# A change to a kernel

A Trainium2 kernel in Tile. Each change is traced through the code before it is run; then its result is given, and at the end why.

## The inputs

The reference program's inputs, by name, type and shape:

~~~text
x: float32 [4096, 64]
adj: float32 [4096, 4096]
L0_gnn_weight: float32 [64, 64]
L0_gnn_bias: float32 [64]
L1_gnn_W: float32 [64, 64]
L1_gnn_b: float32 [64]
L1_gnn_scale: float32 []
L1_gnn_Wq: float32 [64, 64]
L1_gnn_bq: float32 [64]
L1_gnn_scale_q: float32 []
L1_gnn_Wk: float32 [64, 64]
L1_gnn_bk: float32 [64]
L1_gnn_scale_k: float32 []
L1_gnn_att_bias: float32 []
L1_gnn_att_scale: float32 []
L2_gnn_W1: float32 [64, 64]
L2_gnn_wih1: float32 [192, 64]
L2_gnn_whh1: float32 [192, 64]
L2_gnn_bih1: float32 [192]
L2_gnn_bhh1: float32 [192]
L2_gnn_W2: float32 [64, 64]
L2_gnn_wih2: float32 [192, 64]
L2_gnn_whh2: float32 [192, 64]
L2_gnn_bih2: float32 [192]
L2_gnn_bhh2: float32 [192]
L3_gnn_W: float32 [64, 64]
~~~

## The kernel

This version passes the check below. Parts that the changes do not touch are left out, as marked.

~~~python
import math
from contextlib import ExitStack
import concourse.bass as bass
import concourse.tile as tile
from concourse import mybir
from concourse.masks import make_identity
from concourse._compat import with_exitstack
F32 = mybir.dt.float32
BF16 = mybir.dt.bfloat16
I32 = mybir.dt.int32
AF = mybir.ActivationFunctionType
ALU = mybir.AluOpType
AX = mybir.AxisListType
I16 = mybir.dt.int16
F8 = mybir.dt.float8e4
P = 128
D = 64
NH = 2
CW = 512
# ... lines 20 to 22 left out
LN_EPS = 1e-5
# ... lines 24 to 30 left out
def general_kernel(ctx: ExitStack, tc: tile.TileContext, t: dict, out: bass.AP):
    nc = tc.nc
    adjT = t["adjT"]
    N = adjT.shape[0]
    NB = N // P
    HB = NB // NH
    HN = N // NH
    NCH = HN // CW
    const = ctx.enter_context(tc.tile_pool(name="const", bufs=1))
# ... lines 40 to 44 left out
    small = ctx.enter_context(tc.tile_pool(name="small", bufs=16))
    accp = ctx.enter_context(tc.tile_pool(name="acc", bufs=1, space=bass.MemoryType.PSUM))
# ... lines 47 to 62 left out
    X = []
# ... lines 64 to 71 left out
    b0 = load("b0", [D, 1], t["L0_b"])
# ... lines 73 to 80 left out
    w3 = load("w3", [D, D], t["L3_w"])
# ... lines 82 to 96 left out
    after = const.tile([P, P], F32, name="after")
    nc.vector.tensor_scalar(after, diff, 0.0, None, op0=ALU.is_gt)
    tri = const.tile([P, P], BF16, name="tri")
# ... lines 100 to 106 left out
    def stat(name="st"):
        return small.tile([P, HB], F32, tag="st", name=name)
    def rows(s, w=D):
        return bcast(s[:, :, None], [P, HB, w])
    def sumsq(v, w=D):
        sq = nm_tile("sq")
        nc.vector.tensor_tensor(sq[:, :, :w], v, v, ALU.mult)
        s = stat("ss")
        nc.vector.tensor_reduce(s, sq[:, :, :w], AX.X, ALU.add)
        return s
    def recip(v):
        r = stat("rc")
        nc.vector.reciprocal(r, v)
        return r
# ... lines 121 to 124 left out
    def relu_ln(xh, dst):
# ... lines 126 to 128 left out
        xc = nm_tile("xc")
# ... lines 130 to 133 left out
        nc.vector.scalar_tensor_tensor(dst, xc, 0.0, rows(recip(v)), op0=ALU.max, op1=ALU.mult)
# ... lines 135 to 148 left out
    def fm_tile(name="fm", **kw):
        return feat.tile([D + 1, HN], F32, tag=kw.pop("tag", "fm"), name=name, **kw)
    def linear(fm, w, k):
        ps = wkp.tile([P, HB, D], F32, tag="wk", name="ps_l")
# ... lines 153 to 164 left out
    def aggregate(m, lhs, weigh, descending, evac, post):
        pairs = list(range(NB // 2))[::-1] if descending else list(range(NB // 2))
        packed = m == D
        for h in range(NH):
            n_acc = NCH // 2 if packed else NCH
            banks = [accp.tile([P, CW], F32, tag=f"acc{c}", name=f"acc{c}") for c in range(n_acc)]
            if packed:
                accs = [banks[c // 2][(c % 2) * D:(c % 2) * D + D, :] for c in range(NCH)]
            else:
                accs = [bank[:m, :] for bank in banks]
# ... lines 175 to 181 left out
            behind = None
            for i, pair in enumerate(pairs):
# ... lines 184 to 186 left out
                for s in range(NCH // 2):
# ... lines 188 to 190 left out
                    behind = (i, pair, s, rhs)
# ... lines 192 to 199 left out
    def evac_copy(m):
        def evac(h, accs):
            agg[h] = feat.tile([D + 2, HN], F32, tag="agg", name="agg", bufs=2)
            if m == D:
                nc.vector.memset(agg[h][D:D + 1, :], 1.0)
            for c in range(NCH):
                cols = slice(c * CW, (c + 1) * CW)
                if c % 2:
                    nc.vector.tensor_copy(agg[h][:m, cols], accs[c])
                else:
                    nc.scalar.activation(agg[h][:m, cols], accs[c], AF.Copy)
        return evac
    S = {}
    def s_tile(layer, h, w=D):
# ... lines 214 to 218 left out
    def pre0(h):
        hn = nm_tile("h0")
        relu_ln(X[h], hn)
        fm = fm_tile("h0T")
# ... lines 223 to 225 left out
    def weigh0(h, i, pair, s, a):
# ... lines 227 to 229 left out
        cols = slice(s * 1024, (s + 1) * 1024)
        for j in (1, 0):
            first = i == 0 and j == 1
# ... lines 233 to 255 left out
    def post0(h):
        def add(g, n, ps):
            nc.vector.tensor_tensor(X[h][:, g:g + n, :], X[h][:, g:g + n, :], ps, ALU.add)
        to_nm(agg[h], D, D, add)
        pre1(h)
    qT, kT = {}, {}
    def lorentz(fm, w, es, dst, negate_time):
        hs = nm_tile("hs")
        nc.scalar.activation(hs, linear(fm, w, D + 1), AF.Copy)
        tm = stat("tm")
        nc.scalar.activation(tm, hs[:, :, 0], AF.Sigmoid)
        nc.vector.tensor_scalar(tm, tm, es, 1.1, op0=ALU.mult, op1=ALU.add)
        sq = sumsq(hs[:, :, 1:], D - 1)
        nc.vector.tensor_scalar(sq, sq, 1e-8, None, op0=ALU.max)
        r = recip(sq)
        t2 = stat("t2")
        nc.vector.tensor_tensor(t2, tm, tm, ALU.mult)
        nc.vector.scalar_tensor_tensor(t2, t2, -1.0, r, op0=ALU.add, op1=ALU.mult)
        nc.scalar.activation(t2, t2, AF.Sqrt)
        nc.vector.tensor_tensor(dst[:, :, 1:], hs[:, :, 1:], rows(t2, D - 1), ALU.mult)
        nc.vector.tensor_scalar(dst[:, :, 0], tm, -1.0 if negate_time else 1.0, None, op0=ALU.mult)
    def pre1(h):
        hn = nm_tile("h1")
        relu_ln(X[h], hn)
        fm = fm_tile("h1T")
# ... lines 281 to 292 left out
        for g in range(HB // 8):
# ... lines 294 to 296 left out
            cols = slice(g * 1024, (g + 1) * 1024)
            nc.scalar.activation(qT[h][:D, cols], ps[:D, :], AF.Copy)
            nc.vector.tensor_copy(qT[h][D:, cols], ps[:D, :])
    def weigh1(h, i, pair, s, a):
        kb = kT[pair // (HB // 2)][:, (pair % (HB // 2)) * P:(pair % (HB // 2) + 1) * P]
        ws = {}
        for c in (2 * s, 2 * s + 1):
            cols = slice(c * CW, (c + 1) * CW)
# ... lines 305 to 314 left out
    def post1(h):
        sup = nm_tile("sup")
        def take(g, n, ps):
            nc.scalar.activation(sup[:, g:g + n, :], ps, AF.Copy)
        to_nm(agg[h], D, D, take)
        sq = nm_tile("sq1")
        nc.vector.tensor_tensor(sq, sup, sup, ALU.mult)
        s = stat("space")
        nc.vector.tensor_reduce(s, sq[:, :, 1:], AX.X, ALU.add)
        nc.vector.tensor_tensor(s, s, sq[:, :, 0], ALU.subtract)
        abs_at_least(s, 1e-8)
        nc.scalar.activation(s, s, AF.Sqrt)
        nc.vector.tensor_tensor(sup, sup, rows(recip(s)), ALU.mult)
        nc.vector.tensor_tensor(X[h], X[h], sup, ALU.add)
        pre2(h)
    G, GT = {}, {}
    def source2(h, step, g, gT):
        G[step, h], GT[step, h] = g, gT
        to_fm(g, gT)
        nc.vector.tensor_copy(s_tile(2 + step, h), linear(gT, ggc_w[step][0], D))
# ... lines 335 to 338 left out
    def gates(h, step, dst):
        _, wih, whh = ggc_w[step]
        mT, xT, x = agg[h], GT[step, h], G[step, h]
# ... lines 342 to 356 left out
            d = feat.tile([P, 4, D], F32, tag="upd", name="upd", bufs=2)
# ... lines 358 to 361 left out
    def post2a(h):
        g = nm_tile("g1", tag="g1", bufs=2)
        gates(h, 0, g)
        source2(h, 1, g, fm_tile("g1T", tag="kT", bufs=2))
    def post2b(h):
        o = nm_tile("o2")
        gates(h, 1, o)
        nc.vector.tensor_tensor(X[h], X[h], o, ALU.add)
        pre3(h)
    def norm(v):
        s = sumsq(v)
        nc.vector.tensor_scalar(s, s, NORM_EPS2, None, op0=ALU.max)
        nc.scalar.activation(s, s, AF.Sqrt)
        return s
    def artanh(x):
        xc = stat("xc")
        nc.vector.tensor_scalar(xc, x, ARTANH_BOUND, None, op0=ALU.min)
        r = stat("at")
        nc.vector.tensor_scalar(r, xc, -1.0, 1.0, op0=ALU.mult, op1=ALU.add)
        q = recip(r)
        nc.vector.scalar_tensor_tensor(q, xc, 1.0, q, op0=ALU.add, op1=ALU.mult)
        nc.scalar.activation(q, q, AF.Ln)
        nc.vector.tensor_scalar(q, q, 0.5, None, op0=ALU.mult)
        x2 = stat("x2")
        nc.vector.tensor_tensor(x2, xc, xc, ALU.mult)
        p = stat("po")
# ... lines 388 to 390 left out
        nc.vector.scalar_tensor_tensor(p, p, 1.0, xc, op0=ALU.add, op1=ALU.mult)
        low = small.tile([P, HB], I32, tag="low", name="low", bufs=2)
        nc.vector.tensor_scalar(low, xc, 0.25, None, op0=ALU.is_lt)
        nc.vector.copy_predicated(q, low, p)
# ... lines 395 to 399 left out
    def rescale(v, length, n):
        nc.vector.tensor_tensor(length, length, recip(n), ALU.mult)
        nc.vector.tensor_tensor(v, v, rows(length), ALU.mult)
    def pre3(h):
        hn = nm_tile("h3")
        relu_ln(X[h], hn)
        fm = fm_tile("h3T")
        to_fm(hn, fm)
        mx = nm_tile("mx")
        nc.scalar.activation(mx, linear(fm, w3, D), AF.Copy)
        xn = norm(hn)
        mn = norm(mx)
        a = artanh(xn)
        nc.vector.tensor_tensor(a, a, mn, ALU.mult)
        nc.vector.tensor_tensor(a, a, recip(xn), ALU.mult)
        rescale(mx, tanh(a), mn)
        g = sumsq(mx)
        nc.vector.tensor_scalar(g, g, -1.0, 1.0, op0=ALU.mult, op1=ALU.add)
        nc.vector.tensor_scalar(g, g, 1e-15, None, op0=ALU.max)
        g = recip(g)
        nc.vector.tensor_scalar(g, g, 2.0, None, op0=ALU.mult)
        s = s_tile(4, h, D + 2)
        nc.vector.tensor_tensor(s[:, :, :D], mx, rows(g), ALU.mult)
        nc.vector.tensor_scalar(s[:, :, D], g, -1.0, None, op0=ALU.add)
        nc.vector.memset(s[:, :, D + 1], 1.0)
    out_nm = out.rearrange("(b p) d -> p b d", p=P)
    def post3(h):
        v = nm_tile("num")
        den, alpha = stat("den"), stat("alpha")
# ... lines 429 to 433 left out
        sgn = stat("sgn")
# ... lines 435 to 437 left out
        nc.vector.tensor_tensor(v, v, rows(recip(den)), ALU.mult)
        n = norm(v)
# ... lines 440 to 442 left out
        n = norm(v)
# ... lines 444 to 446 left out
        n = norm(v)
        rescale(v, artanh(n), n)
        nc.vector.tensor_scalar(v, v, 0.0, None, op0=ALU.max)
        n = norm(v)
        u = stat("u")
        nc.vector.tensor_copy(u, n)
        rescale(v, tanh(u), n)
        nc.vector.tensor_tensor(X[h], X[h], v, ALU.add)
        nc.sync.dma_start(out_nm[:, h * HB:(h + 1) * HB, :], X[h])
    for h in range(NH):
        pre0(h)
    aggregate(D, lhs_of(0), weigh0, True, evac0, post0)
    aggregate(D, lhs_of(1), weigh1, False, evac_copy(D), post1)
    aggregate(D, lhs_of(2), plain, False, evac_copy(D), post2a)
    aggregate(D, lhs_of(3), plain, False, evac_copy(D), post2b)
    aggregate(D + 2, lhs_of(4), plain, False, evac_copy(D + 2), post3)
NQ = 4
QB = 8
CB = 4
W0 = float(2.0 ** 27)
class Layout:
    def __init__(self):
        self.n = 0
        self.at = {}
        for name, width in (("w0", 2 * D), ("w1", 2 * D), ("wkq", 4 * D), ("gw1", 2 * D), ("gw2", 2 * D),
                            ("w3", 2 * D), ("b1", D), ("bkq", 2 * D), ("b0", 1), ("gb1", 6), ("gb2", 6),
                            ("scales", 5), ("g1", 8 * D), ("g2", 8 * D)):
            self.at[name] = slice(self.n, self.n + width)
            self.n += width
# ... lines 476 to 490 stand in the diff
@with_exitstack
def fast_kernel(ctx: ExitStack, tc: tile.TileContext, t: dict, out: bass.AP, flag: bass.AP):
    nc = tc.nc
    adjT = t["adjT"]
    N = adjT.shape[0]
    NB = N // P
    L = Layout()
    const = ctx.enter_context(tc.tile_pool(name="fconst", bufs=1))
# ... lines 499 to 505 stand in the diff
        return psp.tile([P, CW], F32, tag="one", name=name, bufs=4)
    def two(name):
        return psp.tile([P, 2 * CW], F32, tag="two", name=name, bufs=2)
    def bank(kind, name):
# ... lines 510 to 517 stand in the diff
    W = const.tile([P, L.at["scales"].stop], F32, name="W")
    x_nm = t["x"].rearrange("(b p) d -> p b d", p=P)
    xq = {}
    def load_x(q):
        xq[q] = b2(f"x{q}")
        nc.scalar.dma_start(xq[q], x_nm[:, q * QB:(q + 1) * QB, :])
    load_x(NQ - 1)
    S_.dma_start(W, t["consts"][:, :L.at["scales"].stop])
    for q in range(NQ - 1)[::-1]:
        load_x(q)
    def w(name, a=0, b=None):
        s = L.at[name]
        return W[:, s.start + a:s.stop if b is None else s.start + b]
# ... lines 531 to 533 left out
    G_.iota(diff, pattern=[[-1, P]], base=0, channel_multiplier=1, allow_small_or_imprecise_dtypes=True)
    after = b2("after", (P, P))
    V.tensor_scalar(after, diff, 0.0, None, op0=ALU.is_gt)
    tri = const.tile([P, P], BF16, name="ftri")
    V.scalar_tensor_tensor(tri, ident, -MAX_NEIGH, after, op0=ALU.mult, op1=ALU.add)
    upd = const.tile([P, P], BF16, name="fupd")
    V.tensor_scalar(upd, tri, -1.0, 1.0, op0=ALU.mult, op1=ALU.add)
    both = const.tile([P, D], F32, name="both")
    V.tensor_tensor(both, ident[:, :D], ident[:, D:], ALU.add)
    es = const.tile([P, 3], F32, name="es")
    S_.activation(es, w("scales", 0, 3), AF.Exp)
    att_mul = const.tile([P, 1], F32, name="fatt_mul")
    V.reciprocal(att_mul, w("scales", 4, 5))
    V.tensor_scalar(att_mul, att_mul, 2.0, None, op0=ALU.mult)
    att_add = const.tile([P, 1], F32, name="fatt_add")
    V.tensor_tensor(att_add, att_mul, w("scales", 3, 4), ALU.add)
    gate_b = const.tile([P, 4], F32, name="gate_b")
    for i in (1, 2):
        V.tensor_tensor(gate_b[:, 2 * i - 2:2 * i], w(f"gb{i}", 0, 2), w(f"gb{i}", 3, 5), ALU.add)
# ... lines 553 to 614 stand in the diff
        return HM[layer, q], LO[layer, q]
    def blocks(v):
        return v.rearrange("p (b d) -> p b d", d=D)
    def add_hm(acc, layer, b, c, rhs, first):
        o = like(acc[c], rhs)
        mm(o, HM[layer, b // QB][:, b % QB, :], rhs, start=first, stop=False)
    def add_lo(acc, layer, b, c, rhs, last):
        o = like(acc[c], rhs)[c * D:(c + 1) * D]
        mm(o, LO[layer, b // QB][:, b % QB, :], rhs, start=False, stop=last)
    def evac(acc, bias=None):
        a = [b2(f"agg{c}", (P, CW)) for c in (0, 1)]
        if bias is None:
            S_.activation(a[0], acc[0], AF.Copy)
            V.tensor_copy(a[1], acc[1])
# ... lines 629 to 643 stand in the diff
        yield from relu_ln(xq[q], h)
        fm = b2("h0T", (P, CW))
        yield from transpose4(h, 1, fm)
        yield from split3(blocks((yield from linear4(fm, w("w0"), 1))), W0, *parts(0, q))
    tiles = [(q, b) for q in range(NQ) for b in range(NB)[::-1]]
    loaded = {}
    def load0(n):
        if n < len(tiles):
            q, b = tiles[n]
# ... lines 653 to 659 stand in the diff
            n = q * NB + NB - 1 - b
            a = A8[q][b // 2][:, b % 2, :]
            G_.tensor_copy(a, loaded.pop(n), saturate=False)
            load0(n + 4)
            wt = b2("w", (P, 2 * CW), I16)
# ... lines 665 to 676 stand in the diff
                add_hm(acc, 0, b, c, w0[c], b == NB - 1)
            add_hm(acc, 0, b - 1, 0, w1[0], False)
        def add_second(b, w0, w1):
            add_hm(acc, 0, b - 1, 1, w1[1], False)
            for i, wt in enumerate((w0, w1)):
                for c in (0, 1):
                    add_lo(acc, 0, b - i, c, wt[c], b - i == 0)
# ... lines 684 to 696 stand in the diff
        return acc
    x_spill = {}
    q_spill = {}
    def post0(q, acc):
        X = b2(f"x{q}")
# ... lines 702 to 764 stand in the diff
            q_spill[q, c] = dram.tile([P, CW], F32, name=f"qs{q}_{c}")
            nc.scalar.dma_start(q_spill[q, c], qd)
    qd = {}
    def load1(q):
        if q < NQ:
            qd[q] = [b2("qd", (P, CW)) for _ in range(2)]
            for c in range(2):
                nc.sync.dma_start(qd[q][c], q_spill[q, c])
    def stream1(q):
        acc = [one(f"acc{c}") for c in (0, 1)]
        def weigh(i, c):
            kb = kT[i // 4][:, (i % 4) * P:(i % 4 + 1) * P]
            ps = two("score").rearrange("p (j n) -> p j n", j=2)
            for j in range(2):
                half = slice(j * D, (j + 1) * D)
                mm(ps[:, j, :], kb[half, :], qd[q][c][half, :])
            g = b4p.tile([P, 2, CW], F32, tag="b4", name="sig")
# ... lines 782 to 793 stand in the diff
                weave.finish()
            gs = []
# ... lines 796 to 807 stand in the diff
        X[q] = b2(f"X{q}")
        nc.sync.dma_start(flat(X[q]), x_spill[q])
# ... lines 810 to 832 stand in the diff
        yield from transpose4(g, kind, gT)
        yield from source2(q, 0, gT, kind)
    g_spill = {}
    def source2(q, step, gT, kind):
        g_spill[step, q] = dram.tile([P, CW], F32, name=f"gs{step}_{q}")
# ... lines 838 to 843 stand in the diff
    state = {}
    def load2(step, q):
        lo, hi = slice(0, D), slice(D, P)
        mx = [b2(f"mx{c}", (P, CW)) for c in (0, 1)]
        xT = b2("xT", (P, CW))
        g = g_spill[step, q]
        nc.sync.dma_start(mx[0][lo, :], g[lo, :])
# ... lines 851 to 861 stand in the diff
            if b % 2:
                weave.draw()
    def layer2(step, post):
# ... lines 865 to 883 stand in the diff
        mx, xT = state.pop((step, q))
# ... lines 885 to 893 stand in the diff
            for c in (0, 1):
# ... lines 895 to 925 stand in the diff
    todo = [(b, q) for b in range(NB) for q in range(NQ)]
    checked = []
    def load_check():
        if todo:
            b, q = todo.pop(0)
            stage = b4p.tile([P, 2 * CW], F32, tag="b4", name="stage")
            nc.sync.dma_start(stage, adjT[b * P:(b + 1) * P, q * 2 * CW:(q + 1) * 2 * CW])
            checked.append((stage, q * NB + b))
    def check(n):
        while n and (todo or checked):
            while todo and len(checked) < 3:
                load_check()
            stage, i = checked.pop(0)
            V.scalar_tensor_tensor(stage, stage, 0.0, stage, op0=ALU.not_equal, op1=ALU.not_equal,
                                   accum_out=odd[:, i:i + 1])
# ... lines 941 to 951 stand in the diff
        r = stat("at", nb)
# ... lines 953 to 960 stand in the diff
        V.tensor_scalar(p, x2, 1.0 / 13, None, op0=ALU.mult)
        for k in (11, 9, 7, 5, 3):
# ... lines 963 to 969 stand in the diff
    S3 = {}
    def pre3(q):
        hn = b2("h3")
        yield from relu_ln(X[q], hn)
        fm = b2("h3T", (P, CW))
        yield from transpose4(hn, 2, fm)
# ... lines 976 to 996 stand in the diff
            v = b2("s3v", (P, CB, D + 1))
            V.tensor_tensor(v[:, :, :D], mx[:, half, :], rows(a[:, half]), ALU.mult)
# ... lines 999 to 1013 stand in the diff
        if u not in dst:
            if (u // 2) % 2 == 0:
                v = [one("acc3") for _ in range(2)]
            else:
                v = two("acc3")
                v = [v[:, :CW], v[:, CW:]]
            dst[u] = [x.rearrange("p (k n) -> p k n", k=2) for x in v]
        for d in range(CB):
            o = dst[u][d // 2][:, d % 2, :W3]
            cols = slice((u % 2) * CW + d * P, (u % 2) * CW + (d + 1) * P)
# ... lines 1024 to 1037 stand in the diff
            check(6)
    def post3(u, banks):
        e = D + 1
        v = b2("num")[:, :CB, :]
        den, alpha = stat("den", CB), stat("alpha", CB)
        n65 = b2("n65", (P, CB, e))
        for k in range(2):
# ... lines 1045 to 1051 stand in the diff
        V.tensor_copy(den, n65[:, :, D])
        V.tensor_scalar(sgn, den, 0.0, 2.0, op0=ALU.is_ge, op1=ALU.mult)
        a = stat("abs", CB)
        V.tensor_scalar(a, den, -1.0, DEN_EPS, op0=ALU.mult, op1=ALU.max)
# ... lines 1056 to 1074 stand in the diff
        nc.sync.dma_start(out_nm[:, u * CB:(u + 1) * CB, :], x)
    for n in range(4):
        load0(n)
    weave.add(pre0(NQ - 1))
# ... lines 1079 to 1089 stand in the diff
        nc.sync.dma_start(gate_w[step], t["consts"][:, L.at[f"g{step + 1}"]])
        layer2(step, post2b if step else post2a)
    layer3()
    weave.finish()
    check(len(todo) + len(checked))
    total = stat("total", 1)
    V.tensor_reduce(total, odd, AX.X, ALU.add)
    flag_ps = one("flag_ps")
    ones = const.tile([P, 1], F32, name="fones")
    V.memset(ones, 1.0)
    mm(flag_ps[:1, :1], total, ones)
    V.tensor_copy(flag, flag_ps[:1, :1])
def pack_consts(given):
# ... lines 1103 to 1105 left out
    def put(name, a, r=0, col=0):
        a = np.asarray(a, np.float32)
        s = L.at[name].start + col
        c[r:r + a.shape[0], s:s + a.shape[1]] = a
    def diag(name, a):
        put(name, a)
        put(name, a, D, a.shape[1])
# ... lines 1113 to 1115 left out
    diag("w3", given("L3_gnn_W"))
    put("b1", np.broadcast_to(given("L1_gnn_b"), (P, D)))
    put("bkq", np.broadcast_to(np.concatenate([given("L1_gnn_bk"), given("L1_gnn_bq")]), (P, 2 * D)))
    put("b0", given("L0_gnn_bias").reshape(D, 1))
    for i, name in enumerate(("scale", "scale_q", "scale_k", "att_bias", "att_scale")):
        put("scales", np.broadcast_to(given("L1_gnn_" + name).reshape(1, 1), (P, 1)), 0, i)
    for i in (1, 2):
        diag(f"gw{i}", given(f"L2_gnn_W{i}"))
        ih, hh = given(f"L2_gnn_wih{i}").T, given(f"L2_gnn_whh{i}").T
        for par in range(2):
            x, m = (0, D) if par == 0 else (D, 0)
            for g, (wm, wx) in enumerate(((0, 0), (1, 1), (None, 2), (2, None))):
                col = (4 * par + g) * D
                if wm is not None:
                    put(f"g{i}", ih[:, wm * D:(wm + 1) * D], m, col)
                if wx is not None:
                    put(f"g{i}", hh[:, wx * D:(wx + 1) * D], x, col)
        for j, name in enumerate(("bih", "bhh")):
# ... lines 1134 to 1137 left out
def kernel(**inputs):
# ... lines 1139 to 1164 left out
    for name, a in host.items():
        arrays[f"in_{name}"] = np.ascontiguousarray(a)
        aps[name] = nc.dram_tensor(f"in_{name}", a.shape, mybir.dt.from_np(a.dtype), kind="ExternalInput").ap()
    out = nc.dram_tensor("out_x", host["x"].shape, F32, kind="ExternalOutput").ap()
    with tile.TileContext(nc) as tc:
        with tc.tile_pool(name="flag", bufs=1) as flagp:
            flag = flagp.tile([1, 1], I32, name="flag")
# ... lines 1172 to 1177 left out
~~~

## The check

Each version is built for the chip and then run in the instruction-level simulator with its race detector on. The run must end, and the outputs must be finite and agree with the reference within bounds. A version can fail by a data race, a semaphore race, a deadlock, NaN or inf, wrong values, a read of memory that it has not written, or a refusal by the build. The simulator fills memory that was never written with NaN and refuses most reads of bytes that still belong to an earlier tile. Tile gives a tile its slot at its first write; tiles of one tag take their slots in the order in which the code first writes them, while other ready work may be reordered; a deadlock over slots is found when the kernel is built. The race detector takes semaphore waits and drains, with what follows from them, as order. Queue order serves between TensorE's matmuls and transposes, except in the row-tile case below; on another engine it does not order a compute instruction's write after an earlier compute instruction's read, whatever the distance. It also counts as data races, when nothing orders them, two engines on one PSUM bank and 32-partition quadrant, reads included; two matmuls from different row tiles of one tiling mode into one bank and quadrant; and two Pool instructions in which different Q7 cores both read or both write the same 16 partitions, the cores being counted from each operand's start partition. A wait on an engine's compute instruction covers its earlier compute instructions. Most reads of SBUF or PSUM bytes last written under another tensor's name are refused, padding included.

## Change 1, to the kernel above

~~~diff
--- before.py
+++ after.py
@@ -476,15 +476,21 @@
 class Weave:
     def __init__(self):
         self.work = []
+        self.room = {}
+        self.width = 1
+    def hop(self, way):
+        for _ in range(self.room.get(way, 1)):
+            yield
     def add(self, work):
         self.work.append(work)
     def draw(self, n=1):
-        while n and self.work:
-            try:
-                next(self.work[0])
-                n -= 1
-            except StopIteration:
-                self.work.pop(0)
+        for _ in range(n):
+            for work in self.work[:self.width]:
+                if next(work, self) is self:
+                    self.work.remove(work)
+    def until(self, key, ready):
+        while key not in ready:
+            self.draw()
     def finish(self):
         while self.work:
             self.draw()
@@ -499,7 +505,7 @@
     b1p = ctx.enter_context(tc.tile_pool(name="fb1", bufs=8))
     b2p = ctx.enter_context(tc.tile_pool(name="fb2", bufs=24))
     b4p = ctx.enter_context(tc.tile_pool(name="fb4", bufs=4))
-    small = ctx.enter_context(tc.tile_pool(name="fsmall", bufs=20))
+    small = ctx.enter_context(tc.tile_pool(name="fsmall", bufs=24))
     psp = ctx.enter_context(tc.tile_pool(name="fps", bufs=1, space=bass.MemoryType.PSUM))
     dram = ctx.enter_context(tc.tile_pool(name="fdram", bufs=1, space=bass.MemoryType.DRAM))
     def one(name):
@@ -510,8 +516,8 @@
         return one(name) if kind == 1 else two(name)[:, :CW]
     def b2(name, shape=(P, QB, D), dtype=F32):
         return b2p.tile(list(shape), dtype, tag="b2", name=name)
-    def stat(name, n=QB):
-        return small.tile([P, QB], F32, tag="st", name=name)[:, :n]
+    def stat(name, n):
+        return small.tile([P, 2 * QB], F32, tag="st", name=name)[:, :n]
     V, S_, G_ = nc.vector, nc.scalar, nc.gpsimd
     ctx.enter_context(tc.manual_schedule())
     weave = Weave()
@@ -553,62 +559,81 @@
     A8 = [[const.tile([P, 2, 2 * CW], F8, name=f"A{q}_{i}") for i in range(NB // 2)] for q in range(NQ)]
     def rows(s, width=D):
         return s[:, :, None].to_broadcast([P, s.shape[1], width])
-    def sumsq(v, width=D, nb=QB):
-        sq = b2("sq")
-        V.tensor_tensor(sq[:, :nb, :width], v, v, ALU.mult)
+    def squares(v, nb=QB):
+        sq = b2("sq")[:, :nb, :v.shape[2]]
+        S_.activation(sq, v, AF.Square)
+        yield from hop("AD")
         s = stat("ss", nb)
-        yield
-        V.tensor_reduce(s, sq[:, :nb, :width], AX.X, ALU.add)
+        V.tensor_reduce(s, sq, AX.X, ALU.add)
         return s
     def recip(v):
         r = stat("rc", v.shape[1])
         V.reciprocal(r, v)
         return r
+    def rsqrt(v, eng):
+        n = v.shape[1]
+        guess = small.tile([P, 2 * QB], I32, tag="st", name="guess")[:, :n]
+        eng.tensor_scalar(guess, v.bitcast(I32), -0.5, float(0x5f3759df), op0=ALU.mult, op1=ALU.add)
+        y = guess.bitcast(F32)
+        for _ in range(3):
+            a = stat("nt", n)
+            eng.tensor_tensor(a, y, y, ALU.mult)
+            if eng is V:
+                V.scalar_tensor_tensor(a, a, -0.5, v, op0=ALU.mult, op1=ALU.mult)
+                z = stat("ny", n)
+                V.scalar_tensor_tensor(z, a, 1.5, y, op0=ALU.add, op1=ALU.mult)
+            else:
+                eng.tensor_tensor(a, a, v, ALU.mult)
+                eng.tensor_scalar(a, a, -0.5, 1.5, op0=ALU.mult, op1=ALU.add)
+                z = stat("ny", n)
+                eng.tensor_tensor(z, a, y, ALU.mult)
+            y = z
+        return y
     def relu_ln(x, dst):
-        m = stat("mean")
+        m = stat("mean", QB)
         V.tensor_reduce(m, x, AX.X, ALU.add)
-        V.tensor_scalar(m, m, 1.0 / D, None, op0=ALU.mult)
+        yield
         xc = b2("xc")
-        yield
-        V.tensor_tensor(xc, x, rows(m), ALU.subtract)
-        yield
-        v = yield from sumsq(xc)
-        V.tensor_scalar(v, v, 1.0 / D, LN_EPS, op0=ALU.mult, op1=ALU.add)
-        S_.activation(v, v, AF.Sqrt)
-        yield
-        yield
-        V.scalar_tensor_tensor(dst, xc, 0.0, rows(recip(v)), op0=ALU.max, op1=ALU.mult)
-        yield
+        V.scalar_tensor_tensor(xc, rows(m), -1.0 / D, x, op0=ALU.mult, op1=ALU.add)
+        yield from hop("DA")
+        v = yield from squares(xc)
+        yield from hop("DG")
+        G_.tensor_scalar(v, v, 1.0 / D, LN_EPS, op0=ALU.mult, op1=ALU.add)
+        r = rsqrt(v, G_)
+        yield from hop("GD")
+        V.scalar_tensor_tensor(dst, xc, 0.0, rows(r), op0=ALU.max, op1=ALU.mult)
+    hop = weave.hop
     def mm(o, lhsT, rhs, start=True, stop=True):
         nc.tensor.matmul(o, lhsT, rhs, start=start, stop=stop, skip_group_check=True)
     def like(o, rhs):
         return o if len(rhs.shape) == 2 else o.rearrange("p (j n) -> p j n", n=rhs.shape[2])
     def transpose4(src, kind, dst):
+        yield from hop("DP")
         ps = bank(kind, "ps_t")
         for j in range(4):
             nc.tensor.transpose(ps[:, j * P:(j + 1) * P], src[:, 2 * j:2 * j + 2, :].rearrange("p t d -> p (t d)"), ident)
-        yield
+        yield from hop("PA")
         S_.activation(dst, ps, AF.Copy)
-        yield
     def linear4(fm, weights, kind):
+        yield from hop("AP")
         ps = bank(kind, "ps_l")
         for j in range(4):
             mm(ps[:, j * P:(j + 1) * P], fm[:, j * P:(j + 1) * P], weights)
-        yield
+        yield from hop("PD")
         return ps
     def flat(v):
         return v.rearrange("p b d -> p (b d)")
     def split3(ps, scale, hm, lo):
         S_.activation(hm[:, :, :D], ps, AF.Copy, scale=scale)
         r = b2("rest")
-        yield
+        yield from hop("AD")
         V.scalar_tensor_tensor(r, ps, scale, hm[:, :, :D], op0=ALU.mult, op1=ALU.subtract)
-        yield
+        yield from hop("DA")
         S_.activation(hm[:, :, D:], r, AF.Copy)
-        yield
+        yield from hop("AD")
         V.tensor_tensor(lo, r, hm[:, :, D:], ALU.subtract)
-        yield
     HM, LO = {}, {}
+    DONE = set()
     def parts(layer, q):
         HM[layer, q] = b2(f"hm{layer}_{q}", (P, QB, 2 * D), BF16)
         LO[layer, q] = b1p.tile([P, QB, D], BF16, tag="b1", name=f"lo{layer}_{q}")
@@ -629,15 +654,16 @@
         else:
             S_.activation(a[0], acc[0], AF.Identity, bias=bias)
             V.tensor_scalar(a[1], acc[1], bias, None, op0=ALU.add)
-        yield
+        yield from hop("AP")
         return a
     def to_nm(a, kind):
         ps = bank(kind, "ps_n")
         for b in range(QB):
             mm(ps[:, b * D:(b + 1) * D], a[b // CB][:, (b % CB) * P:(b % CB + 1) * P], both)
-            if b % 3 == 2:
+            if b == 3:
+                yield from hop("DP")
+            elif b % 2:
                 yield
-        yield
         return blocks(ps)
     def pre0(q):
         h = b2("h0")
@@ -653,7 +679,7 @@
             loaded[n] = b4p.tile([P, 2 * CW], F32, tag="b4", name="stage")
             nc.sync.dma_start(loaded[n], adjT[b * P:(b + 1) * P, q * 2 * CW:(q + 1) * 2 * CW])
     def stream0(q):
-        cnt = two("cnt")
+        cnt = [two(f"cnt{c}")[:, :CW] for c in (0, 1)]
         acc = [one(f"acc{c}") for c in (0, 1)]
         cols = [slice(c * CW, (c + 1) * CW) for c in (0, 1)]
         def turn(b):
@@ -665,12 +691,12 @@
             for c in (0, 1):
                 if b < NB - 1:
                     before = A8[q][(b + 1) // 2][:, (b + 1) % 2, :]
-                    mm(cnt[:, cols[c]], upd, before[:, cols[c]], start=False, stop=False)
-                mm(cnt[:, cols[c]], tri, a[:, cols[c]], start=b == NB - 1, stop=b == 0)
+                    mm(cnt[c], upd, before[:, cols[c]], start=False, stop=False)
+                mm(cnt[c], tri, a[:, cols[c]], start=b == NB - 1, stop=b == 0)
                 if c == 0:
-                    S_.activation(wt[:, cols[c]], cnt[:, cols[c]], AF.Relu, scale=-128.0)
+                    S_.activation(wt[:, cols[c]], cnt[c], AF.Relu, scale=-128.0)
                 else:
-                    V.tensor_scalar(wt[:, cols[c]], cnt[:, cols[c]], -128.0, 0.0, op0=ALU.mult, op1=ALU.max)
+                    V.tensor_scalar(wt[:, cols[c]], cnt[c], -128.0, 0.0, op0=ALU.mult, op1=ALU.max)
             return [wt[:, x].bitcast(BF16) for x in cols]
         def add_first(b, w0, w1):
             for c in (0, 1):
@@ -684,13 +710,15 @@
         behind = None
         for b in range(1, NB, 2)[::-1]:
             w0 = turn(b)
+            weave.draw()
             if behind:
                 add_first(*behind)
-            weave.draw(2)
+            weave.draw()
             w1 = turn(b - 1)
+            weave.draw()
             if behind:
                 add_second(*behind)
-            weave.draw(2)
+            weave.draw()
             behind = (b, w0, w1)
         add_first(*behind)
         add_second(*behind)
@@ -702,63 +730,74 @@
         nc.scalar.dma_start(X, x_nm[:, q * QB:(q + 1) * QB, :])
         a = yield from evac(acc, w("b0"))
         ps = yield from to_nm(a, 1)
+        yield from hop("PD")
         V.tensor_tensor(X, X, ps, ALU.add)
-        yield
         yield from pre1(q, X)
     S1, kT = {}, {}
-    def lorentz(hs, e, outs, sign):
-        tm = stat("tm")
-        S_.activation(tm, hs[:, :, 0], AF.Sigmoid)
-        sq = yield from sumsq(hs[:, :, 1:], D - 1)
+    def lorentz(hs, e):
+        n = len(hs) * QB
+        tm, ss = stat("tm", n), stat("ss", n)
+        for i, h in enumerate(hs):
+            part = slice(i * QB, (i + 1) * QB)
+            sq = b2("sq")[:, :, :D - 1]
+            S_.activation(sq, h[:, :, 1:], AF.Square)
+            S_.activation(tm[:, part], h[:, :, 0], AF.Sigmoid)
+            yield from hop("AD")
+            V.tensor_reduce(ss[:, part], sq, AX.X, ALU.add)
+            V.tensor_scalar(tm[:, part], tm[:, part], e[i], 1.1, op0=ALU.mult, op1=ALU.add)
+        yield from hop("DG")
+        G_.tensor_scalar(ss, ss, 1e-8, None, op0=ALU.max)
+        t2 = stat("t2", n)
+        G_.tensor_tensor(t2, tm, tm, ALU.mult)
+        G_.tensor_scalar(t2, t2, -1.0, None, op0=ALU.add)
+        G_.tensor_tensor(ss, ss, t2, ALU.mult)
+        f = stat("f", n)
+        G_.tensor_tensor(f, t2, rsqrt(ss, G_), ALU.mult)
+        yield from hop("GD")
+        return tm, f
+    def stretch(h, tm, f, o, s, sign):
+        n, k = o.shape[1], o.shape[2]
+        G_.tensor_scalar(o[:, :, :, 0], tm[:, s, None].to_broadcast([P, n, k]), sign, None, op0=ALU.mult)
+        V.tensor_tensor(o[:, :, :, 1:], h[:, s, None, 1:].to_broadcast([P, n, k, D - 1]),
+                        f[:, s, None, None].to_broadcast([P, n, k, D - 1]), ALU.mult)
         yield
-        V.tensor_scalar(tm, tm, e, 1.1, op0=ALU.mult, op1=ALU.add)
-        V.tensor_scalar(sq, sq, 1e-8, None, op0=ALU.max)
-        r = recip(sq)
-        t2 = stat("t2")
-        V.tensor_tensor(t2, tm, tm, ALU.mult)
-        V.scalar_tensor_tensor(t2, t2, -1.0, r, op0=ALU.add, op1=ALU.mult)
-        S_.activation(t2, t2, AF.Sqrt)
-        yield
-        yield
-        for o, s in outs:
-            n, k = o.shape[1], o.shape[2]
-            V.tensor_tensor(o[:, :, :, 1:], hs[:, s, None, 1:].to_broadcast([P, n, k, D - 1]),
-                            t2[:, s, None, None].to_broadcast([P, n, k, D - 1]), ALU.mult)
-            V.tensor_scalar(o[:, :, :, 0], tm[:, s, None].to_broadcast([P, n, k]), sign, None, op0=ALU.mult)
-            yield
     def pre1(q, X):
         h = b2("h1")
         yield from relu_ln(X, h)
         x_spill[q] = dram.tile([P, QB * D], F32, name=f"xs{q}")
-        nc.scalar.dma_start(x_spill[q], flat(X))
+        nc.sync.dma_start(x_spill[q], flat(X))
         fm = b2("h1T", (P, CW))
         yield from transpose4(h, 1, fm)
         hs = b2("hs")
         ps = yield from linear4(fm, w("w1"), 1)
         V.tensor_tensor(hs, blocks(ps), w("b1")[:, None, :].to_broadcast([P, QB, D]), ALU.add)
-        yield
+        yield from hop("DA")
         every = slice(0, QB)
         S1[q] = b2(f"S1_{q}")
-        yield from lorentz(hs, es[:, 0:1], [(S1[q][:, :, None, :], every)], 1.0)
+        tm, f = yield from lorentz([hs], [es[:, 0:1]])
+        yield from stretch(hs, tm, f, S1[q][:, :, None, :], every, 1.0)
         fm = b2("hlT", (P, CW))
         yield from transpose4(S1[q], 1, fm)
         hk, hq = b2("hk"), b2("hq")
+        yield from hop("AP")
         for g in range(2):
             ps = one("ps_kq")
             for j in range(2):
                 mm(ps[:, j * 2 * P:(j + 1) * 2 * P], fm[:, (2 * g + j) * P:(2 * g + j + 1) * P], w("wkq"))
-            yield
+            yield from hop("PD")
             v = ps.rearrange("p (b t d) -> p b t d", t=2, d=D)
             for i, h in enumerate((hk, hq)):
                 V.tensor_tensor(h[:, g * CB:(g + 1) * CB, :], v[:, :, i, :],
                                 w("bkq", i * D, (i + 1) * D)[:, None, :].to_broadcast([P, CB, D]), ALU.add)
-            yield
+        yield from hop("DA")
+        tm, f = yield from lorentz([hk, hq], [es[:, 2:3], es[:, 1:2]])
         y = b2("k")
-        yield from lorentz(hk, es[:, 2:3], [(y[:, :, None, :], every)], 1.0)
+        yield from stretch(hk, tm[:, :QB], f[:, :QB], y[:, :, None, :], every, 1.0)
+        ys = [b2("q", (P, CB, 2, D)) for _ in range(2)]
+        for c in range(2):
+            yield from stretch(hq, tm[:, QB:], f[:, QB:], ys[c], slice(c * CB, (c + 1) * CB), -1.0)
         kT[q] = b2(f"kT{q}", (P, CW))
         yield from transpose4(y, 1, kT[q])
-        ys = [b2("q", (P, CB, 2, D)) for _ in range(2)]
-        yield from lorentz(hq, es[:, 1:2], [(ys[c], slice(c * CB, (c + 1) * CB)) for c in range(2)], -1.0)
         for c in range(2):
             qd = b2("qd", (P, CW))
             yield from transpose4(ys[c].rearrange("p b t d -> p (b t) d"), 1, qd)
@@ -782,12 +821,11 @@
             S_.activation(g, ps, AF.Sigmoid, bias=att_add, scale=att_mul)
             V.tensor_tensor(g, g, A8[q][i][:, :, c * CW:(c + 1) * CW], ALU.mult)
             return g
-        def add(i, gs):
-            for c in (0, 1):
-                for j in range(2):
-                    b = 2 * i + j
-                    mm(acc[c][j * D:(j + 1) * D, :], S1[b // QB][:, b % QB, :], gs[c][:, j, :],
-                       start=i == 0, stop=i == NB // 2 - 1)
+        def add(c, i, gs):
+            for j in range(2):
+                b = 2 * i + j
+                mm(acc[c][j * D:(j + 1) * D, :], S1[b // QB][:, b % QB, :], gs[c][:, j, :],
+                   start=i == 0, stop=i == NB // 2 - 1)
         behind = None
         for i in range(NB // 2):
             if i == NB // 2 - 4:
@@ -796,12 +834,15 @@
             for c in (0, 1):
                 gs.append(weigh(i, c))
                 weave.draw(2 if q == 0 else 1)
-            if behind:
-                add(*behind)
+            for c in (0, 1):
+                if behind:
+                    add(c, *behind)
+                weave.draw(2 if q == 0 else 1)
             behind = (i, gs)
             if i == 8:
                 load1(q + 1)
-        add(*behind)
+        for c in (0, 1):
+            add(c, *behind)
         return acc
     X = {}
     def post1(q, acc, kind):
@@ -810,23 +851,24 @@
         sup = b2("sup")
         a = yield from evac(acc)
         ps = yield from to_nm(a, kind)
+        yield from hop("PA")
+        sq = b2("sq")
+        S_.activation(sq, ps, AF.Square)
         S_.activation(sup, ps, AF.Copy)
-        yield
-        sq = b2("sq")
-        V.tensor_tensor(sq, sup, sup, ALU.mult)
-        yield
-        s = stat("space")
+        yield from hop("AD")
+        s = stat("space", QB)
         V.tensor_reduce(s, sq[:, :, 1:], AX.X, ALU.add)
         V.tensor_tensor(s, s, sq[:, :, 0], ALU.subtract)
-        a = stat("abs")
+        a = stat("abs", QB)
         V.tensor_scalar(a, s, -1.0, 1e-8, op0=ALU.mult, op1=ALU.max)
         V.tensor_tensor(s, s, a, ALU.max)
-        S_.activation(s, s, AF.Sqrt)
-        yield
-        yield
-        V.tensor_tensor(sup, sup, rows(recip(s)), ALU.mult)
+        yield from hop("DG")
+        r = rsqrt(s, G_)
+        yield from hop("GD")
+        V.tensor_tensor(sup, sup, rows(r), ALU.mult)
         yield
         V.tensor_tensor(X[q], X[q], sup, ALU.add)
+        yield
         g = b2("g0")
         yield from relu_ln(X[q], g)
         gT = b2("gT", (P, CW))
@@ -838,6 +880,8 @@
         nc.scalar.dma_start(g_spill[step, q], gT)
         ps = yield from linear4(gT, w(f"gw{step + 1}"), kind)
         yield from split3(blocks(ps), 1.0, *parts(2 + step, q))
+        yield from hop("DP")
+        DONE.add((2 + step, q))
     def a8(q, b):
         v = A8[q][b // 2][:, b % 2, :].rearrange("p (j c n) -> p c j n", c=2, n=P)
         return lambda c: v[:, c]
@@ -851,11 +895,13 @@
         nc.sync.dma_start(mx[1][hi, :], g[hi, :])
         nc.sync.dma_start(xT, g)
         state[step, q] = mx, xT
-    def sum2(acc, layer, q, bs):
-        for b in bs:
+    def sum2(acc, layer, q, bs, checks=0):
+        for i, b in enumerate(bs):
             for c in (0, 1):
                 add_hm(acc, layer, b, c, a8(q, b)(c), b == 0)
             weave.draw()
+            if i % 3 == 0 and checks > i // 3:
+                check(1)
         for b in bs:
             for c in (0, 1):
                 add_lo(acc, layer, b, c, a8(q, b)(c), b == NB - 1)
@@ -865,19 +911,19 @@
         layer = 2 + step
         pieces = [range(k * QB, (k + 1) * QB) for k in range(NQ)]
         accs = {}
-        for q in (0, 1):
-            accs[q] = [one(f"acc{c}") for c in (0, 1)]
-            for bs in pieces[:-1]:
+        for k, bs in enumerate(pieces[:-1]):
+            weave.until((layer, k), DONE)
+            for q in (0, 1):
+                if k == 0:
+                    accs[q] = [one(f"acc{c}") for c in (0, 1)]
                 sum2(accs[q], layer, q, bs)
-        weave.finish()
+        weave.until((layer, NQ - 1), DONE)
         for q in range(NQ):
             load2(step, q)
             if q > 1:
                 accs[q] = [one(f"acc{c}") for c in (0, 1)]
             for bs in pieces[-1:] if q < 2 else pieces:
-                sum2(accs[q], layer, q, bs)
-                if q > 1:
-                    check(5)
+                sum2(accs[q], layer, q, bs, 3)
             weave.add(post(q, accs.pop(q)))
     def gates(q, step, acc):
         lo, hi = slice(0, D), slice(D, P)
@@ -885,9 +931,10 @@
         mt = b2("mt", (P, CW))
         for c, (own, other) in enumerate(((lo, hi), (hi, lo))):
             S_.activation(mt[other, :], acc[c][own, :], AF.Copy)
-            yield
+        yield from hop("AD")
+        for c, (own, other) in enumerate(((lo, hi), (hi, lo))):
             V.tensor_tensor(mx[c][other, :], acc[c][other, :], mt[other, :], ALU.add)
-        yield
+        yield from hop("DP")
         gw, gb = gate_w[step], w(f"gb{step + 1}")
         rz, ih = two("rz"), two("ih")
         for i, o in enumerate((rz[:, :CW], rz[:, CW:], ih[:, CW:], ih[:, :CW])):
@@ -895,31 +942,32 @@
                 k = (4 * c + i) * D
                 mm(o[lo if c == 0 else hi, :], gw[:, k:k + D], mx[c])
             yield
+        yield from hop("PA")
         r, z = b2("r", (P, CW)), b2("z", (P, CW))
         S_.activation(r, rz[:, :CW], AF.Sigmoid, bias=gate_b[:, 2 * step:2 * step + 1])
         S_.activation(z, rz[:, CW:], AF.Sigmoid, bias=gate_b[:, 2 * step + 1:2 * step + 2])
-        yield
+        yield from hop("AD")
         V.scalar_tensor_tensor(r, ih[:, CW:], gb[:, 5:6], r, op0=ALU.add, op1=ALU.mult)
         V.tensor_tensor(r, r, ih[:, :CW], ALU.add)
-        yield
+        yield from hop("DA")
         S_.activation(r, r, AF.Tanh, bias=gb[:, 2:3])
-        yield
+        yield from hop("AD")
         V.tensor_tensor(xT, xT, r, ALU.subtract)
         V.tensor_tensor(xT, xT, z, ALU.mult)
         V.tensor_tensor(xT, xT, r, ALU.add)
-        yield
+        yield from hop("DA")
         S_.activation(xT, xT, AF.Relu)
-        yield
         return xT
     def post2a(q, acc):
         x = yield from gates(q, 0, acc)
         yield from source2(q, 1, x, 2)
     def post2b(q, acc):
         o = yield from gates(q, 1, acc)
+        yield from hop("AP")
         ps = two("ps_o")[:, :CW]
         for j in range(4):
             nc.tensor.transpose(ps[:, j * P:(j + 1) * P], o[:, j * P:(j + 1) * P], ident)
-        yield
+        yield from hop("PD")
         V.tensor_tensor(X[q], X[q], blocks(ps), ALU.add)
         yield from pre3(q)
     odd = const.tile([P, NQ * NB], F32, name="odd")
@@ -941,11 +989,13 @@
             load_check()
             n -= 1
     def norm(v, nb=QB):
-        s = yield from sumsq(v, D, nb)
+        s = yield from squares(v, nb)
+        yield
         V.tensor_scalar(s, s, NORM_EPS2, None, op0=ALU.max)
-        S_.activation(s, s, AF.Sqrt)
-        yield
-        return s
+        r = rsqrt(s, V)
+        n = stat("norm", nb)
+        V.tensor_tensor(n, s, r, ALU.mult)
+        return n, r
     def artanh(x, nb=QB):
         xc = stat("axc", nb)
         V.tensor_scalar(xc, x, ARTANH_BOUND, None, op0=ALU.min)
@@ -953,8 +1003,9 @@
         V.tensor_scalar(r, xc, -1.0, 1.0, op0=ALU.mult, op1=ALU.add)
         q = recip(r)
         V.scalar_tensor_tensor(q, xc, 1.0, q, op0=ALU.add, op1=ALU.mult)
+        yield from hop("DA")
         S_.activation(q, q, AF.Ln)
-        yield
+        yield from hop("AD")
         x2 = stat("x2", nb)
         V.tensor_tensor(x2, xc, xc, ALU.mult)
         p = stat("po", nb)
@@ -963,7 +1014,7 @@
             V.scalar_tensor_tensor(p, p, 1.0 / k, x2, op0=ALU.add, op1=ALU.mult)
         V.scalar_tensor_tensor(p, p, 1.0, xc, op0=ALU.add, op1=ALU.mult)
         V.tensor_scalar(q, q, 0.5, None, op0=ALU.mult)
-        low = small.tile([P, QB], I32, tag="low", name="flow", bufs=2)[:, :nb]
+        low = small.tile([P, 2 * QB], I32, tag="st", name="flow")[:, :nb]
         V.tensor_scalar(low, xc, 0.25, None, op0=ALU.is_lt)
         V.copy_predicated(q, low, p)
         return q
@@ -976,21 +1027,22 @@
         ps = yield from linear4(fm, w("w3"), 2)
         mx = b2("mxn")
         S_.activation(mx, blocks(ps), AF.Copy)
-        xn = yield from norm(hn)
-        mn = yield from norm(mx)
+        xn, xr = yield from norm(hn)
+        mn, mr = yield from norm(mx)
         a = yield from artanh(xn)
         V.tensor_tensor(a, a, mn, ALU.mult)
-        V.tensor_tensor(a, a, recip(xn), ALU.mult)
+        V.tensor_tensor(a, a, xr, ALU.mult)
         V.tensor_scalar(a, a, TANH_CLAMP, None, op0=ALU.min)
+        yield from hop("DA")
         S_.activation(a, a, AF.Tanh)
-        yield
-        g = stat("gam")
+        yield from hop("AD")
+        g = stat("gam", QB)
         V.tensor_tensor(g, a, a, ALU.mult)
         V.tensor_scalar(g, g, -1.0, 1.0, op0=ALU.mult, op1=ALU.add)
         V.tensor_scalar(g, g, 1e-15, None, op0=ALU.max)
         g = recip(g)
         V.tensor_scalar(g, g, 2.0, None, op0=ALU.mult)
-        V.tensor_tensor(a, a, recip(mn), ALU.mult)
+        V.tensor_tensor(a, a, mr, ALU.mult)
         V.tensor_tensor(a, a, g, ALU.mult)
         for c in range(2):
             half = slice(c * CB, (c + 1) * CB)
@@ -999,15 +1051,17 @@
             V.tensor_scalar(v[:, :, D], g[:, half], -1.0, None, op0=ALU.add)
             s = S3[q, c] = b2(f"S3_{q}_{c}", (P, CB, W3), BF16)
             e = D + 1
-            yield
+            yield from hop("DA")
             S_.activation(s[:, :, :e], v, AF.Copy)
-            yield
+            yield from hop("AD")
             V.tensor_tensor(v, v, s[:, :, :e], ALU.subtract)
-            yield
+            yield from hop("DA")
             S_.activation(s[:, :, e:2 * e], v, AF.Copy)
-            yield
+            yield from hop("AD")
             V.tensor_tensor(s[:, :, 2 * e:3 * e], v, s[:, :, e:2 * e], ALU.subtract)
             G_.memset(s[:, :, 3 * e:], 1.0)
+        yield from hop("DP")
+        DONE.add((4, q))
     out_nm = out.rearrange("(b p) d -> p b d", p=P)
     dst = {}
     def sum3(u, lo, hi):
@@ -1024,14 +1078,16 @@
             for b in range(lo, hi):
                 mm(o, A8[u // 2][b // 2][:, b % 2, cols], S3[b // QB, b % QB // CB][:, b % CB, :],
                    start=b == 0 and d % 2 == 0, stop=b == NB - 1)
-                if b % 8 == 7:
+                if b % 4 == 3:
                     weave.draw()
     def layer3():
         late = NB - QB
         first = (0, 1, 2)
-        for u in first:
-            sum3(u, 0, late)
-        weave.finish()
+        for k in range(NQ - 1):
+            weave.until((4, k), DONE)
+            for u in first:
+                sum3(u, k * QB, k * QB + QB)
+        weave.until((4, NQ - 1), DONE)
         for u in range(2 * NQ):
             sum3(u, late if u in first else 0, NB)
             weave.add(post3(u, dst.pop(u)))
@@ -1045,7 +1101,7 @@
             o, ps = n65[:, 2 * k:2 * k + 2, :], banks[k]
             S_.activation(o, ps[:, :, :e], AF.Copy)
             V.tensor_copy(alpha[:, 2 * k:2 * k + 2], ps[:, :, 3 * e])
-            yield
+            yield from hop("AD")
             V.tensor_tensor(o, o, ps[:, :, e:2 * e], ALU.add)
             V.tensor_tensor(o, o, ps[:, :, 2 * e:3 * e], ALU.add)
         sgn = stat("sgn", CB)
@@ -1056,19 +1112,22 @@
         V.tensor_tensor(den, den, a, ALU.max)
         V.scalar_tensor_tensor(den, sgn, -1.0, den, op0=ALU.add, op1=ALU.mult)
         V.tensor_tensor(v, n65[:, :, :D], rows(recip(den)), ALU.mult)
-        n = yield from norm(v, CB)
+        yield from hop("DA")
+        n, nr = yield from norm(v, CB)
         a = yield from artanh(n, CB)
         V.scalar_tensor_tensor(a, a, 0.5, alpha, op0=ALU.mult, op1=ALU.mult)
         V.tensor_scalar(a, a, ARTANH_MAX, -ARTANH_MAX, op0=ALU.min, op1=ALU.max)
-        V.tensor_tensor(a, a, recip(n), ALU.mult)
+        V.tensor_tensor(a, a, nr, ALU.mult)
         V.tensor_tensor(v, v, rows(a), ALU.mult)
         V.tensor_scalar(v, v, 0.0, None, op0=ALU.max)
-        n = yield from norm(v, CB)
+        yield from hop("DA")
+        n, nr = yield from norm(v, CB)
         th = stat("th", CB)
         V.tensor_scalar(th, n, TANH_CLAMP, None, op0=ALU.min)
+        yield from hop("DA")
         S_.activation(th, th, AF.Tanh)
-        yield
-        V.tensor_tensor(th, th, recip(n), ALU.mult)
+        yield from hop("AD")
+        V.tensor_tensor(th, th, nr, ALU.mult)
         V.tensor_tensor(v, v, rows(th), ALU.mult)
         x = X[u // 2][:, (u % 2) * CB:(u % 2 + 1) * CB, :]
         V.tensor_tensor(x, x, v, ALU.add)
@@ -1079,11 +1138,15 @@
     weave.finish()
     for q in range(NQ - 1)[::-1]:
         weave.add(pre0(q))
+    weave.room = dict(DA=1, DP=2, AP=2, AD=1, DG=1, GD=3)
     for q in range(NQ):
         weave.add(post0(q, stream0(q)))
     load1(0)
+    weave.room = dict(DA=3, DP=4, AP=2, AD=1, DG=3, GD=3)
     for q in range(NQ):
         weave.add(post1(q, stream1(q), 1 if q < NQ - 1 else 2))
+    weave.room = dict(DA=2, DP=3, AP=2, AD=2, PA=2, PD=2, DG=2, GD=5)
+    weave.width = 2
     gate_w = []
     for step in range(2):
         gate_w.append(b2(f"g{step}", (P, 8 * D)))
~~~

### Trace

1. The diff, in order.
 - `Weave`: adds `room`, `width`, `hop` and `until`; `draw` now advances up to `width` generators.
 - Pool `small`: `bufs` 20 to 24, tiles twice as wide. Statistics: `squares` on ScalarE, `rsqrt` on VectorE or GpSimd, through tag `st`.
 - `relu_ln`, `transpose4`, `linear4`, `split3`, `evac`, `to_nm`: yields become hops.
 - `stream0`: `cnt` becomes two tiles of tag `two`.
 - `lorentz`/`stretch`, `pre1`: batched statistics; the `x_spill` store moves to the sync queue.
 - `stream1`: `add` is split by `c`, with more draws.
 - `post1`: squares read from PSUM. `source2` and `pre3` add keys to `DONE`.
 - `sum2` adds `checks`; `layer2`, `layer3`: `until` replaces `finish`.
 - `gates`, `post2b`, `norm`, `artanh`, `post3`: hops and reciprocal roots.
 - The end sets `room` three times and `width = 2` before layer 2.

2. `Weave`. `next(work, self) is self` is true only at exhaustion, and the loop runs over a slice copy, so `remove` is safe. Can `until` spin with no work? Keys (2, q) come from `source2(q, 0, ...)`, (3, q) from `post2a` and (4, q) from `post2b` through `pre3`. Every q of the previous stage is added before the wait, so each key arrives.

3. `rsqrt`. `guess` is an I32 tile read through a bitcast of itself, so its bytes are written first. The computation is bits*(-0.5)+0x5f3759df, the usual initial guess, and three Newton steps bring it near fp32 accuracy. All Pool operands are in SBUF and cover 128 partitions, so core k reads only what core k wrote. In `post1`, s = max(s, a) is at least 1e-8. Closed.

4. `cnt`. `two(name)` has two slots of two banks each, and `one` has four slots: 4 + 4 = 8 banks. `stream0` now holds both `two` slots. Do the woven works then need a `two`? `pre0` and `post0` pass kind 1, and `pre1` uses kind 1 and `one("ps_kq")`. No `two` is requested, and each new q's `cnt` follows the last reads of the old one. Closed.

5. `stretch` writes column 0 from GpSimd and columns 1 on from VectorE. These are disjoint bytes, and `f` and `tm` are written before. `lorentz` with two inputs fills `ss` and `tm` halves [0:8] and [8:16] before Pool reads them. The tile has 2*QB = 16 columns. It fits.

6. Layer 2 start. `accs[0]` and `accs[1]` occupy all four `one` slots. Does pending work need a `one`? `stream1(3)` calls `weave.finish()` before its end, so only `post1(3)` remains, with kind 2. Its last action is `DONE.add((2, 3))`, after which the generator ends in the same draw. At the first `weave.add(post2a(0))` the list is therefore empty.

7. Draws per `sum2`. The eight `add_hm` trips draw once each. The `add_lo` trips draw `if b % 2`: b = 24..31 gives four. That is 12 draws per piece; `check(1)` draws nothing. So `post2a(0)`, called A, takes 12 steps during q = 1, then `post2a(1)`, called B, is added. During q = 2 each draw advances A then B, with A's step = B's step + 12.

8. Steps of `post2a` with `room` AD=2, DP=3, PA=2, DA=2, AP=2, PD=2.
 - Step 1: `mt` activations (yields 1, 2). Step 3: VectorE adds (3, 4, 5).
 - Steps 6 to 9: the four gate matmul groups. `rz` is first written at 6, `ih` at 8. Hop PA takes 10, 11.
 - Step 12: ScalarE reads `rz` for r and z (12, 13). Step 14: VectorE reads `ih` (14, 15).
 - Step 16: Tanh (16, 17). Step 18: VectorE (18, 19). Step 20: Relu, then `linear4` begins with hop AP (20, 21).
 - Step 22: `ps_l = two(...)` is written by TensorE; hop PD (22, 23).
 - Step 24: `split3` starts with `S_.activation(hm[:, :, :D], ps, AF.Copy, scale=scale)`.

9. Do A and B fit in two `two` slots? A's `rz` is released at A12 and its `ih` at A14 (beside B2). B's `rz` takes a slot at B6 (beside A18), and B's `ih` the other at B8 (beside A20). Then A22 runs beside B10: `ps_l` is a third tile of tag `two`. Both slots are B's. `rz` of B frees only after ScalarE's reads at B12, and `ih` of B only after VectorE's reads at B14.

10. Where does B12 stand on ScalarE? A24 and B12 fall in the same draw, and A is `work[0]`, so A24's activation is written first. ScalarE is strict FIFO according to the Trainium skill's PSUM page. The chain is:
 - ScalarE's A24 waits for TensorE's A22 matmuls into `ps_l`;
 - those wait for a `two` slot, so at the earliest for B12's read of `rz`;
 - B12 stands behind A24 on ScalarE.
 This closes into a cycle. VectorE's B14 cannot free `ih` instead, because it reads B's `r`, written by B12. The kernel calls `tc.manual_schedule()`, whose name says that the written order is kept, so B12 would not be moved ahead.

11. With the old `draw`, one generator ran to its end before the next, so B's `rz` was not opened while A still had `ps_l` to make. `width = 2` is what overlaps them.

12. The same pairing for step 1: `post2b` writes `ps_o` at A22 and reads it on VectorE at A24. ScalarE's B12 is not behind that read, so B's `rz` is released and the pair proceeds. The cycle belongs to step 0.

13. Remaining places. In `stream1`, both `score` slots rotate and the woven `post0` work uses `one`. The PSUM reads in `post1` (Square and Copy) are both on ScalarE. `flow` moves to tag `st` as a full I32 tile, written before `copy_predicated`. The `x_spill` store and reload are ordered by Tile's dependencies. None shows a fault.

14. Weighing. Values, written bytes, PSUM bank count and operand legality close. The overlap of `post2a(0)` and `post2a(1)` asks for a third `two` tile whose reader precedes on ScalarE the read that would free a slot. The counts come from static loops, so this is met on every build that keeps code order. The forecast is a deadlock over slots, found at build; the doubt lies in how strictly order is kept.

Verdict before the run: it deadlocks (chance of passing: 23 in 100).

### Result

The version deadlocked.

~~~text
DeadlockException: Deadlock detected!
Tile ps_l_4775 (needed by I-4776, InstMatmult from kernel.py::607) is waiting for a slot of tag 'two' of pool 'fps' (bufs=2); all of that tag's slots are held by ih_4748, rz_4747.
Tile stage_4826 (needed by I-4827, InstDMACopy from kernel.py::980) is waiting for a slot of tag 'b4' of pool 'fb4' (bufs=4); all of that tag's slots are held by stage_4738, stage_4756, stage_4799, stage_4813.
If the tiles on a line above must be live at the same time, raise bufs= for their tag or give some of them another tag.
  line 1232, in kernel: with tile.TileContext(nc) as tc:
~~~

## Trying a fix

Steps 9 and 10 found it: ps_l_4775 is `post2a(0)`'s `linear4` tile; rz_4747 and ih_4748 are `post2a(1)`'s. stage_4826, from `load_check`, waits on tag `b4`, likely as a consequence. Kind-2 tiles must wait until the `rz` reads are written; `pre3` needs this too.

~~~diff
--- before.py
+++ after.py
@@ -479,4 +479,5 @@
         self.room = {}
         self.width = 1
+        self.gated = False
     def hop(self, way):
         for _ in range(self.room.get(way, 1)):
@@ -610,4 +611,6 @@
     def transpose4(src, kind, dst):
         yield from hop("DP")
+        while kind == 2 and weave.gated:
+            yield
         ps = bank(kind, "ps_t")
         for j in range(4):
@@ -617,4 +620,6 @@
     def linear4(fm, weights, kind):
         yield from hop("AP")
+        while kind == 2 and weave.gated:
+            yield
         ps = bank(kind, "ps_l")
         for j in range(4):
@@ -938,4 +943,5 @@
         gw, gb = gate_w[step], w(f"gb{step + 1}")
         rz, ih = two("rz"), two("ih")
+        weave.gated = True
         for i, o in enumerate((rz[:, :CW], rz[:, CW:], ih[:, CW:], ih[:, :CW])):
             for c in (0, 1):
@@ -947,4 +953,5 @@
         S_.activation(r, rz[:, :CW], AF.Sigmoid, bias=gate_b[:, 2 * step:2 * step + 1])
         S_.activation(z, rz[:, CW:], AF.Sigmoid, bias=gate_b[:, 2 * step + 1:2 * step + 2])
+        weave.gated = False
         yield from hop("AD")
         V.scalar_tensor_tensor(r, ih[:, CW:], gb[:, 5:6], r, op0=ALU.add, op1=ALU.mult)
~~~

`ps_l` now follows the `rz` reads, a delay of three draws. The guard also covers `post2b(2)`, whose step 39 `ps_t` met step 9 of `post2b(3)`, with both slots taken. `layer3` opens `dst[2]` in tag `two` after 16 draws, when both gate tiles are already read. The peer that opens the gates never waits on the flag, so no spin arises. Shifted lifetimes in `b2` and `st`, or an untested later fault, remain the doubt. Chance of passing: 76 in 100.

The patched version passed the check.

The pass bears out the cause; the patched version was not run on a chip. The patch cures the fault and gives up overlap while `weave.gated` holds. `two("ps_o")` stays unguarded, and a later change of `room` should recheck it. "never waits on the flag" holds only between setting and clearing; later, the same generator tests it in `linear4` of `source2` or in `pre3`.

## Why change 1 failed

Where the written order is kept, a tile that waits for a slot must not have its own reader ahead, on one engine, of the read that frees the slot. The Trainium skill's PSUM page calls ScalarE's queue strict FIFO; that the written order is kept here is what step 10 reads from the name of `tc.manual_schedule()`. Before the change, `draw` ran one generator to its end before the next, so no younger gate tiles were open while an older `ps_l` was still to come.

On a chip. The build stops while the instructions are being ordered, so no program exists and nothing reaches a chip.

The trace in hindsight. The forecast was right. Steps 9 and 10 decided it, on the counts of steps 7 and 8, which hold.

Step 10 leaned on a guess: what `tc.manual_schedule()` keeps is inferred from its name. The message fits that reading.

Step 12 looked only at `ps_o`, at an offset of twelve steps. The patched version passes with `ps_o` unguarded, which agrees with it. For the later pair, `post2b(2)` and `post2b(3)`, the printed yields give an offset of 30, so `ps_t` of step 39 would stand beside step 9. Its reader on ScalarE, in step 41, would come before the `rz` reads of step 12, so "The cycle belongs to step 0" in step 12 is false. No run showed that pair on its own.

To carry over. When a change interleaves generators that ran one after another, line up the steps of every pair that can overlap, since offsets differ from pair to pair, and count live tiles per tag. For each extra tile, check whether its reader stands, on an engine whose written order is kept, ahead of the read that would free a slot.
